# A change to a kernel

A Trainium2 kernel in raw Bass. Each change is traced through the code before it is run; then its result is given, and at the end why.

## The inputs

The reference program's inputs, by name, type and shape:

~~~text
x: float32 [32, 32, 256]
ctx_768: float32 [32, 257, 192]
L0_xattn_Wq: float32 [256, 1024]
L0_xattn_Wk: float32 [192, 1024]
L0_xattn_Wv: float32 [192, 1024]
L0_xattn_Wo: float32 [1024, 256]
L0_xattn_bo: float32 [256]
L0_attn_W_qkv: float32 [256, 768]
L0_attn_b_qkv: float32 [768]
L0_attn_W_out: float32 [256, 256]
L0_attn_b_out: float32 [256]
L0_attn_rel_bias: float32 [513, 16]
L0_ffn_w_gate: float32 [704, 256]
L0_ffn_w_up: float32 [704, 256]
L0_ffn_w_down: float32 [256, 704]
L1_xattn_Wq: float32 [256, 256]
L1_xattn_bq: float32 [256]
L1_xattn_Wk: float32 [192, 256]
L1_xattn_bk: float32 [256]
L1_xattn_Wv: float32 [192, 256]
L1_xattn_bv: float32 [256]
L1_xattn_Wo: float32 [256, 256]
L1_xattn_bo: float32 [256]
L1_attn_Wq: float32 [256, 256]
L1_attn_Wk: float32 [256, 256]
L1_attn_Wv: float32 [256, 256]
L1_attn_gamma: float32 [1]
L1_ffn_W: float32 [256, 256]
L1_ffn_b: float32 [256]
L1_ffn_V_r: float32 [256, 32]
L1_ffn_C: float32 [256, 32]
L2_xattn_w_q: float32 [256, 1024]
L2_xattn_w_k: float32 [192, 1024]
L2_xattn_w_v: float32 [192, 1024]
L2_xattn_w_o: float32 [1024, 256]
L2_xattn_b_o: float32 [256]
L2_attn_key_w: float32 [256, 256]
L2_attn_key_b: float32 [256]
L2_attn_vq_w: float32 [512, 256]
L2_attn_out_w: float32 [256, 256]
L2_attn_out_b: float32 [256]
L2_ffn_gate_w: float32 [256, 8]
L2_ffn_gate_b: float32 [8]
L2_ffn_w1: float32 [8, 256, 1024]
L2_ffn_b1: float32 [8, 1024]
L2_ffn_w2: float32 [8, 1024, 256]
L2_ffn_b2: float32 [8, 256]
L3_xattn_ln1_g: float32 [256]
L3_xattn_ln1_b: float32 [256]
L3_xattn_ln2_g: float32 [192]
L3_xattn_ln2_b: float32 [192]
L3_xattn_Wq: float32 [256, 256]
L3_xattn_bq: float32 [256]
L3_xattn_Wk: float32 [192, 256]
L3_xattn_bk: float32 [256]
L3_xattn_Wv: float32 [192, 256]
L3_xattn_bv: float32 [256]
L3_xattn_Wo: float32 [256, 256]
L3_xattn_bo: float32 [256]
L3_attn_Wq: float32 [256, 256]
L3_attn_bq: float32 [256]
L3_attn_Wk: float32 [256, 256]
L3_attn_bk: float32 [256]
L3_attn_Wv: float32 [256, 256]
L3_attn_bv: float32 [256]
L3_attn_Wo: float32 [256, 256]
L3_attn_bo: float32 [256]
L3_ffn_Wg: float32 [256, 8]
L3_ffn_bg: float32 [8]
L3_ffn_W1: float32 [8, 256, 1024]
L3_ffn_b1: float32 [8, 1024]
L3_ffn_W2: float32 [8, 1024, 256]
L3_ffn_b2: float32 [8, 256]
~~~

## The kernel

This version passes the check below. Parts that the changes do not touch are left out, as marked.

~~~python
from contextlib import ExitStack
import numpy as np
import concourse.bass as bass
from concourse import mybir
ALU = mybir.AluOpType
ACT = mybir.ActivationFunctionType
F32 = mybir.dt.float32
F32R = mybir.dt.float32r
U32 = mybir.dt.uint32
BF16 = mybir.dt.bfloat16
AX = mybir.AxisListType
P = 128
BATCH, SEQ, D = 32, 32, 256
TOKENS = BATCH * SEQ
TILES = TOKENS // P
PER_TILE = P // SEQ
CD = D // P
# ... lines 18 to 30 left out
        self.bank = [ctx.enter_context(nc.psum_tensor(f"bank{i}", [P, 512], F32)) for i in range(8)]
class Stage:
    def __init__(self, core, ctx, name):
        self.core, self.ctx, self.name, self.sems = core, ctx, name, []
# ... lines 35 to 40 left out
    def sem(self, name):
        self.sems.append(self.core.nc.alloc_semaphore(f"{self.name}_{name}"))
        return self.sems[-1]
class Chain:
    def __init__(self, eng, sem, start=0):
        self.eng, self.sem, self.n, self.start = eng, sem, 0, start
# ... lines 47 to 52 left out
    def __init__(self, st, twice=False, xn=None):
        self.core, self.twice = st.core, twice
# ... lines 55 to 102 left out
        core = self.core
# ... lines 104 to 111 left out
        core = self.core
# ... lines 113 to 117 left out
def stage_low_rank(core):
    nc, d = core.nc, core.dram
    LOADS = 4
    with ExitStack() as ctx:
        st = Stage(core, ctx, "lowrank")
# ... lines 123 to 134 left out
        x_done = st.sem("x_done")
# ... lines 136 to 150 left out
        def _(pe):
# ... lines 152 to 156 left out
            for t in range(TILES):
                if t % 4 == 0:
                    pe.wait_ge(ln.xnT_ready, CD * (t // 4 + 1))
                if t >= 4:
                    pe.wait_ge(x_done, t - 3)
# ... lines 162 to 170 left out
        def _(dve):
# ... lines 172 to 178 left out
            for t in range(TILES):
                dve.wait_ge(y_done, t + 1)
                dve.wait_ge(b_added, t + 1)
                nc.vector.tensor_tensor(core.x[:, t, :], core.x[:, t, :], core.bank[4 + t % 4][:, 0:D],
                                        ALU.add).then_inc(x_done, 1)
def stage_wide_attention(core, name, wq, wk, wv, wo, bo, first):
    nc, d = core.nc, core.dram
    HEADS, GROUP, HD = 16, 4, 64
# ... lines 187 to 189 left out
    INNER = HEADS * HD
    QCH = INNER // P
    QM = QCH // 2
    SCALE = HD ** -0.5
    GROUPS = HEADS // GROUP
    UNITS = PER_TILE * GROUPS
    ALL = TILES * UNITS
    RING, PAIRS = 4, 3
    EXP, NORM, TURN, PV, OUT = 1, 2, 3, 6, 6
# ... lines 199 to 205 stand in the diff
        st = Stage(core, ctx, name)
        ln = Norm(st)
        wq_s = st.sb("wq", [P, CD, INNER])
# ... lines 209 to 211 left out
        wv1, wv2 = st.sb("wv1", [P, INNER]), st.sb("wv2", [P, INNER])
# ... lines 213 to 220 left out
        qk1 = [st.sb(f"qk1_{n}", [P, 2, GROUPS, PER_TILE, P], F32R) for n in ("hi", "lo")]
        qk2 = st.sb("qk2", [P, 2, GROUPS, PER_TILE, P], F32R)
# ... lines 223 to 227 left out
        oT = [st.sb(f"oT{n}", [P, GROUPS * GROUP, PER_TILE, SEQ]) for n in (1, 2)]
        aT = st.sb("aT", [P, QCH, P])
        wq_loaded, wk_loaded = st.sem("wq_loaded"), st.sem("wk_loaded")
        wv_loaded, wo_loaded = st.sem("wv_loaded"), st.sem("wo_loaded")
# ... lines 232 to 238 left out
        m0_filled, m1_filled, m2_filled = st.sem("m0_filled"), st.sem("m1_filled"), st.sem("m2_filled")
        start_filled = st.sem("start_filled")
        q0_ready, q1_ready = st.sem("q0_ready"), st.sem("q1_ready")
        qk_hi_ready, qk_ready = st.sem("qk_hi_ready"), st.sem("qk_ready")
        scores_done, negmax_ready = st.sem("scores_done"), st.sem("negmax_ready")
        probs_ready, rsum_ready, norm_ready = st.sem("probs_ready"), st.sem("rsum_ready"), st.sem("norm_ready")
# ... lines 245 to 253 stand in the diff
            return {0: 0, 1: 1, 4: 2}[n] if j == 0 else M_START + (j - 1) * M_FILLS + n
        def fold_banks(j, g):
            return START[g] if j == 0 else (M0, M1)
        def folds(j, g, odd):
            return (j * GROUPS + g) * 2 + odd
        def group_of(g, odd):
            return g // 2 * 2 + odd
        def by_batch(bank):
            return bank.rearrange("p (h b q) -> p b h q", h=GROUP, q=SEQ)
        def unit_of(n):
            return n // UNITS, n % UNITS // GROUPS, n % GROUPS
# ... lines 265 to 275 left out
        def _(sp):
# ... lines 277 to 306 left out
            sp.dma_start(wv1[:], wv[0:P]).then_inc(wv_loaded, 16)
            for k in range(2):
                sp.dma_start(wv2[k * C2:(k + 1) * C2], wv[P:CTX]).then_inc(wv_loaded, 16)
# ... lines 310 to 317 left out
            else:
                for n in range(PER_TILE, BATCH):
                    sp.wait_ge(oT_ready, n // PER_TILE * UNITS + (n % PER_TILE + 1) * GROUPS - UNITS)
                    load_parts(n)
        @block.gpsimd
        def _(pool):
# ... lines 324 to 326 left out
            def split(n, piece):
# ... lines 328 to 331 left out
                if piece == 0:
                    pool.wait_ge(T_loaded[b], (i + 1) * 48)
                    if i:
                        pool.wait_ge(oT_ready, (i - 1) * UNITS + (b + 1) * GROUPS)
# ... lines 336 to 368 left out
        def _(pe):
            def queries(j, m, chunks):
                bank, filled = [(M0, m0_filled), (M1, m1_filled)][m]
                if j and chunks[0] == 0:
                    pe.wait_ge(qk_ready, folds(j - 1, GROUPS - 1, m) + 1)
                for k in chunks:
                    ch = m * QM + k
                    for c in range(CD):
                        mm = nc.tensor.matmul(bank[:, k * P:(k + 1) * P], wq_s[:, c, ch * P:(ch + 1) * P],
                                              core.xnT[:, c, j * P:(j + 1) * P], start=(c == 0), stop=(c == CD - 1))
                if chunks[-1] == QM - 1:
                    mm.then_inc(filled, 1)
            def to_context(j, g):
                if g == 0:
                    pe.wait_ge(wk_loaded, 16)
                    pe.wait_ge(q0_ready, j + 1)
                    pe.wait_ge(q1_ready, j + 1)
                elif j:
# ... lines 387 to 392 stand in the diff
                        r = slice(odd * P // 2, (odd + 1) * P // 2)
                        mm = nc.tensor.matmul(bank[:, k * P:(k + 1) * P], wk_s[r, h // 2, g % 2 * P:(g % 2 + 1) * P], qT[r, h // 2, :],
                                              start=True, stop=True, tile_position=(odd * P // 2, 0))
                        if k == GROUP - 1:
                            mm.then_inc(start_filled if bank is not M0 and bank is not M1 else [m0_filled, m1_filled][odd], 1)
            def scores(n):
                j, b, G = unit_of(n)
                if b == 0:
                    pe.wait_ge(qk_ready, folds(j, G // 2 * 2 + 1, G % 2) + 1)
                if G == 0:
                    T_ready(pe, j, b)
                if n >= 2:
                    pe.wait_ge(probs_ready, n - 1)
                elif G == 0:
                    pe.wait_ge(qk_ready, folds(0, 1, 1) + 1)
                out = SB[n % 2][:, 0:KE]
                unit = lambda qk: qk[:, j % 2, G, b, :]
                part = lambda k, c: ctxT[:, b, k, c, :]
                nc.tensor.matmul(out, unit(qk1[0]), part(0, 0), start=True, stop=False)
                nc.tensor.matmul(out, unit(qk1[0]), part(1, 0), start=False, stop=False)
                nc.tensor.matmul(out, unit(qk1[1]), part(0, 0), start=False, stop=False)
                nc.tensor.matmul(out, unit(qk2), part(0, 1), start=False, stop=False)
                nc.tensor.matmul(out, unit(qk2), part(1, 1), start=False, stop=True).then_inc(scores_done, 1)
# ... lines 416 to 422 left out
            def probs_ctx(n):
                j, b, G = unit_of(n)
                pe.wait_ge(probsT_ready, n + 1)
                if n >= 3:
                    pe.wait_ge(oT_ready, n - 1)
                else:
                    pe.wait_ge(qk_ready, folds(0, 2, 0) + 1)
# ... lines 430 to 435 left out
                    nc.tensor.matmul(OB[:, 0:2 * P], first_hi(c), lo[:, c], start=False, stop=False)
                    nc.tensor.matmul(OB[:, 0:2 * P], first_lo(c), hi[:, c], start=False, stop=(c == 1))
                for c in range(2):
# ... lines 439 to 462 stand in the diff
                    pe.wait_ge(aT_ready, j * 2 + 2)
                for c in chunks:
                    mm = nc.tensor.matmul(M2[:, 0:D], aT[:, c, :], wo_s[:, c, :], start=(c == 0), stop=(c == QCH - 1))
                if chunks[-1] == QCH - 1:
                    mm.then_inc(m2_filled, 1)
# ... lines 468 to 470 left out
            for m in range(2):
                queries(0, m, range(QM))
            ln.pe(pe, 1)
            pe.wait_ge(ln.xnT_ready, 2 * CD)
            for g in range(GROUPS):
                to_context(0, g)
            for t in range(ALL + UNITS):
# ... lines 478 to 495 stand in the diff
        def _(act):
            def queries(j):
                act.wait_ge(m0_filled, m_fill(j, 0) + 1)
                nc.scalar.mul(qT[:, 0:QM, :].rearrange("p k n -> p (k n)"), M0, SCALE).then_inc(q0_ready, 1)
# ... lines 500 to 504 left out
            def fold_hi(j, g, odd):
                folded(act, j, g, odd)
                to = (qk2 if g % 2 else qk1[0])[:, j % 2, group_of(g, odd)].rearrange("p b (h q) -> p b h q", q=SEQ)
                nc.scalar.copy(to, by_batch(fold_banks(j, g)[odd])).then_inc(qk_hi_ready, 1)
            def exp(n):
# ... lines 510 to 512 left out
                nc.scalar.activation(probs[:, n % RING, :], SB[n % 2][:, 0:KV], ACT.Exp, bias=negmax[:, n % RING:n % RING + 1],
# ... lines 514 to 517 left out
            def probsT_hi(n):
                act.wait_ge(turned, n + 1)
                if n >= 2 * PAIRS:
                    act.wait_ge(pv_done, n // 2 - PAIRS + 1)
# ... lines 522 to 529 stand in the diff
            for g in range(GROUPS):
                for odd in range(2):
                    fold_hi(0, g, odd)
            for t in range(ALL + UNITS):
                j, s = divmod(t, UNITS)
                ahead, behind = j + 1 < TILES, j > 0
                if 0 <= t - EXP < ALL:
                    exp(t - EXP)
                if ahead and s - 1 in FOLD:
                    fold_hi(j + 1, FOLD.index(s - 1), 1)
                if 0 <= t - NORM < ALL:
                    normalise(t - NORM)
                if 0 <= t - TURN < ALL:
# ... lines 543 to 550 stand in the diff
        def _(dve):
            def queries(j):
                dve.wait_ge(m1_filled, m_fill(j, 0) + 1)
                nc.vector.tensor_scalar(qT[:, QM:QCH, :].rearrange("p k n -> p (k n)"), M1, SCALE, None, ALU.mult).then_inc(q1_ready, 1)
            def fold_lo(j, g, odd):
                dve.wait_ge(qk_hi_ready, folds(j, g, odd) + 1)
                at = lambda qk, r: qk[r, j % 2, group_of(g, odd)].rearrange("p b (h q) -> p b h q", q=SEQ)
# ... lines 558 to 563 left out
                nc.vector.tensor_tensor(lo, by_batch(fold_banks(j, g)[odd][r, :]), hi, ALU.subtract).then_inc(qk_ready, 1)
# ... lines 565 to 574 left out
            def out(n):
                j, b, G = unit_of(n)
                heads = slice((G - 1) * GROUP, (G + 1) * GROUP)
                by_head = lambda a: a.rearrange("p (h q) -> p h q", q=SEQ)
                dve.wait_ge(pv_done, n // 2 + 1)
                if n == 1:
                    dve.wait_ge(last_loaded, 16)
                for k in range(2):
# ... lines 583 to 589 stand in the diff
            for g in range(GROUPS):
                for odd in range(2):
                    fold_lo(0, g, odd)
            for t in range(ALL + UNITS):
                j, s = divmod(t, UNITS)
                ahead, behind = j + 1 < TILES, j > 0
                if ahead and s - 1 in FOLD:
                    fold_lo(j + 1, FOLD.index(s - 1), 0)
                if t < ALL:
                    largest(t)
                if 0 <= t - EXP < ALL:
                    sums(t - EXP)
                if ahead and s - 1 in FOLD:
                    fold_lo(j + 1, FOLD.index(s - 1), 1)
                if 0 <= t - TURN < ALL:
                    probsT_lo(t - TURN)
                if 0 <= t - OUT < ALL and (t - OUT) % 2:
# ... lines 607 to 609 left out
                if t == UNITS - 1:
                    dve.wait_ge(bo_added, TILES)
                if behind and s == UNITS - 1:
                    add(j - 1)
def stage_clipped_attention(core, name, wq, wk, wv, wo, bo, bq, bk, bv, clamp):
    nc, d = core.nc, core.dram
    HEADS, GROUP, HD = 16, 4, 16
# ... lines 617 to 619 left out
    HPC = P // HD
    STRIP = 32
    SHARE = STRIP // HD
    SCALE = HD ** -0.5
    GROUPS = HEADS // GROUP
    UNITS = PER_TILE * GROUPS
    ALL = TILES * UNITS
# ... lines 627 to 633 stand in the diff
        ln = Norm(st)
        wq_s = st.sb("wq", [P, CD, D])
        wo_s = st.sb("wo", [P, CD, D])
# ... lines 637 to 639 left out
        wv1, wv2 = st.sb("wv1", [P, HEADS, STRIP]), st.sb("wv2", [P, HEADS, STRIP])
        bq_s, bk_s, bv_s = [st.sb(n, [P, CD]) for n in ("bq", "bk", "bv")]
        bq_now = st.sb("bq_now", [P, CD])
        own = st.sb("own", [P, HPC])
# ... lines 644 to 656 left out
        oT = [st.sb(f"oT{n}", [P, HEADS, PER_TILE, SEQ]) for n in (1, 2)]
        aT = st.sb("aT", [P, CD, P])
        wq_loaded, wk_loaded = st.sem("wq_loaded"), st.sem("wk_loaded")
        wv_loaded, wo_loaded = st.sem("wv_loaded"), st.sem("wo_loaded")
# ... lines 661 to 667 left out
        m2_filled = st.sem("m2_filled")
# ... lines 669 to 672 left out
        pv_done, oT_ready = st.sem("pv_done"), st.sem("oT_ready")
        aT_ready, x_done = st.sem("aT_ready"), st.sem("x_done")
        banks = [b[:, :] for b in core.bank]
        SB, TB, (OB, QB, KB, M2) = banks[0:2], banks[2:4], banks[4:8]
# ... lines 677 to 682 left out
        def _(sp):
# ... lines 684 to 703 left out
            sp.dma_start(wv1[:, :, :], wv[0:P]).then_inc(wv_loaded, 16)
            for k in range(2):
                sp.dma_start(wv2[k * C2:(k + 1) * C2], wv[P:CTX]).then_inc(wv_loaded, 16)
            sp.dma_start(bv_s[:, :], bv).then_inc(wv_loaded, 16)
            sp.dma_start(wo_s[:, :, :], wo.rearrange("(c p) n -> p c n", p=P)).then_inc(wo_loaded, 16)
            for n in range(PER_TILE, BATCH):
                sp.wait_ge(k_done, (n - PER_TILE + 1) * CD)
                load_T(n)
                sp.wait_ge(pv_done, (n - PER_TILE + 1) * GROUPS // 2)
                load_N(n)
        @block.gpsimd
        def _(pool):
# ... lines 716 to 721 left out
            def spread(j, i):
                b, c, part = i // 4, i // 2 % 2, i % 2
# ... lines 724 to 755 left out
        def _(pe):
            def queries(j):
                pe.wait_ge(wq_loaded, 32)
                if j:
                    pe.wait_ge(qs_ready, j * CD)
                for k in range(CD):
                    for c in range(CD):
                        mm = nc.tensor.matmul(QB[:, k * P:(k + 1) * P], wq_s[:, c, k * P:(k + 1) * P], core.xnT[:, c, j * P:(j + 1) * P],
                                              start=(c == 0), stop=(c == CD - 1))
                mm.then_inc(q_done, 1)
# ... lines 766 to 779 left out
            def scores(n):
                j, b, G = unit_of(n)
                c = G // 2
                if G == 0:
                    pe.wait_ge(blocks_ready, j * BLOCKS + (b + 1) * 4)
                pe.wait_ge(k_ready, n // GROUPS * CD + c + 1)
                if n >= 2:
                    pe.wait_ge(clamp_done, n - 1)
                out = SB[n % 2][:, 0:KE]
                hi, lo = [q_blocks[:, j % 2, c, part, b, G % 2 * P:(G % 2 + 1) * P] for part in range(2)]
                k_hi, k_lo = [kT[:, n // GROUPS % 2, c, part, :] for part in range(2)]
                nc.tensor.matmul(out, hi, k_hi, start=True, stop=False)
                nc.tensor.matmul(out, hi, k_lo, start=False, stop=False)
                nc.tensor.matmul(out, lo, k_hi, start=False, stop=True).then_inc(scores_done, 1)
# ... lines 794 to 800 left out
            def probs_ctx(n):
                j, b, G = unit_of(n)
                pe.wait_ge(probsT_ready, n + 1)
                if n >= 3:
                    pe.wait_ge(oT_ready, n - 1)
# ... lines 806 to 811 left out
                    nc.tensor.matmul(OB[:, 0:2 * P], first_hi(c), lo[:, c], start=False, stop=False)
                    nc.tensor.matmul(OB[:, 0:2 * P], first_lo(c), hi[:, c], start=False, stop=(c == 1))
                for c in range(2):
# ... lines 815 to 834 stand in the diff
                pe.wait_ge(aT_ready, j * 2 + 2)
                for c in range(CD):
                    mm = nc.tensor.matmul(M2[:, 0:D], aT[:, c, :], wo_s[:, c, :], start=(c == 0), stop=(c == CD - 1))
                mm.then_inc(m2_filled, 1)
# ... lines 839 to 842 left out
            queries(0)
            ln.pe(pe, 1)
            pe.wait_ge(ln.xnT_ready, 2 * CD)
            for t in range(ALL + UNITS):
# ... lines 847 to 863 stand in the diff
        def _(act):
            def queries(j):
                act.wait_ge(q_done, j + 1)
                if j >= 2:
                    act.wait_ge(blocks_ready, (j - 1) * BLOCKS)
                for c in range(CD):
                    nc.scalar.activation(qs[:, j % 2, c, :], QB[:, c * P:(c + 1) * P], ACT.Identity, bias=bq_now[:, c:c + 1],
                                         scale=SCALE).then_inc(qs_ready, 1)
            def key_hi(n, c):
                act.wait_ge(k_done, n * CD + c + 1)
                nc.scalar.activation(kT[:, n % 2, c, 0, :], KB[:, 0:KE], ACT.Identity, bias=bk_s[:, c:c + 1]).then_inc(k_hi_ready, 1)
            def exp(n):
# ... lines 876 to 878 left out
                nc.scalar.activation(probs[:, n % RING, :], clamped[:, n % 2, :], ACT.Exp, bias=negmax[:, n % RING:n % RING + 1],
                                     accum_out=psum[:, n % RING:n % RING + 1]).then_inc(probs_ready, 1)
            def probsT_hi(n):
# ... lines 882 to 884 left out
                nc.scalar.copy(probsT[0][:, n // 2 % PAIRS, :, n % 2, :], TB[n % 2][:, 0:2 * P].rearrange("p (c n) -> p c n", c=2)).then_inc(
                    probsT_hi_ready, 1)
            def out(n):
                j, b, G = unit_of(n)
                heads = slice((G - 1) * GROUP, (G + 1) * GROUP)
                by_head = lambda a: a.rearrange("p (h q) -> p h q", q=SEQ)
                act.wait_ge(pv_done, n // 2 + 1)
                if n == 1:
                    act.wait_ge(last_loaded, 16)
                for k in range(2):
# ... lines 895 to 902 stand in the diff
            nc.scalar.mul(bq_now[:, :], bq_s[:, :], SCALE).then_inc(bq_ready, 1)
            for c in range(CD):
                key_hi(0, c)
            ln.act(act, 0)
            act.wait_ge(bq_ready, 1)
            queries(0)
            ln.act(act, 1)
            for t in range(ALL + UNITS):
                j, s = divmod(t, UNITS)
                if t == 0:
                    act.wait_ge(wv_loaded, 64)
                if 0 <= t - EXP < ALL:
                    exp(t - EXP)
                if t < ALL and key_step(t):
                    key_hi(*key_step(t))
                if 0 <= t - TURN < ALL:
# ... lines 919 to 926 stand in the diff
        def _(dve):
            def key_weight_lo():
                dve.wait_ge(wk_hi_ready, 1)
# ... lines 930 to 944 left out
                nc.vector.reciprocal(rsum[:, n % RING:n % RING + 1], psum[:, n % RING:n % RING + 1]).then_inc(rsum_ready, 1)
            def probsT_lo(n):
                dve.wait_ge(probsT_hi_ready, n + 1)
# ... lines 948 to 954 stand in the diff
                for c in range(CD):
                    key_lo(0, c)
            ln.dve(dve, [start])
            for t in range(ALL + UNITS):
                j, s = divmod(t, UNITS)
                if t < ALL:
                    largest(t)
                if 0 <= t - EXP < ALL:
                    sums(t - EXP)
                if t < ALL and key_step(t):
                    key_lo(*key_step(t))
                if 0 <= t - TURN < ALL:
                    probsT_lo(t - TURN)
                if t == UNITS - 1:
                    dve.wait_ge(bo_added, TILES)
                if j and s == ADD:
# ... lines 971 to 983 left out
def stage_attn0(core):
    nc, d = core.nc, core.dram
    HEADS, HD = 16, 16
    HPC = P // HD
# ... lines 988 to 990 left out
    SOFT, SUM, TURN, WO, ADD = 1, 2, 3, 4, 5
    with ExitStack() as ctx:
        st = Stage(core, ctx, "attn0")
# ... lines 994 to 1011 left out
        oT = st.sb("oT", [P, 2, CD, P])
        loaded = st.sem("loaded")
        qk_done, qk_ready = st.sem("qk_done"), st.sem("qk_ready")
# ... lines 1015 to 1026 left out
        oT_ready = st.sem("oT_ready")
        y_done = st.sem("y_done")
        x_done = st.sem("x_done")
        bo_added = st.sem("bo_added")
        steps = st.sem("dve_steps")
        bank = [b[:, :] for b in core.bank]
# ... lines 1033 to 1048 left out
        def _(pool):
# ... lines 1050 to 1056 left out
            for s in range(TILES + SUM):
                if s < TILES:
                    t = s
                    pool.wait_ge(qk_ready, 4 if t < 4 else 8)
# ... lines 1061 to 1077 left out
        def _(pe):
            ln.pe(pe)
            pe.wait_ge(loaded, 16 * LOADS)
            for n in range(2):
                pe.wait_ge(ln.xnT_ready, CD * (n + 1))
                for f in range(4):
                    k = 4 * n + f
                    if k >= 2:
                        pe.wait_ge(qk_ready, k - 1)
# ... lines 1087 to 1096 left out
            pe.wait_ge(qk_ready, 8)
            pe.wait_ge(v_ready, 8)
            for s in range(TILES + WO):
# ... lines 1100 to 1111 left out
                if TURN <= s < TILES + TURN:
                    t = s - TURN
                    pe.wait_ge(probsT_ready, t + 1)
                    if t >= 2:
                        pe.wait_ge(oT_ready, t - 1)
                    for h in range(HEADS):
                        r = h % HPC // PAIR * PAIR * HD
                        mm = nc.tensor.matmul(bank[2 + t % 2][r:r + PAIR * HD, h // HPC * P:(h // HPC + 1) * P], v[:, t, h, :],
                                              probsT[:, t % 2, h, :], start=(h % PAIR == 0), stop=(h % PAIR == PAIR - 1),
                                              tile_position=(0, r))
                    mm.then_inc(pv_done, 1)
                if s >= WO:
                    t = s - WO
                    pe.wait_ge(oT_ready, t + 1)
                    if t >= 2:
                        pe.wait_ge(x_done, t - 1)
# ... lines 1128 to 1132 left out
        def _(act):
# ... lines 1134 to 1142 left out
            for s in range(SOFT, TILES + TURN):
# ... lines 1144 to 1149 left out
                if s >= TURN:
# ... lines 1151 to 1154 left out
                    for c in range(CD):
                        done = nc.scalar.activation(oT[:, t % 2, c, :], bank[2 + t % 2][:, c * P:(c + 1) * P], ACT.Identity,
                                                    bias=b_cols[:, 2 * CD + c:2 * CD + c + 1])
                    done.then_inc(oT_ready, 1)
        @block.vector
        def _(dve):
# ... lines 1161 to 1164 left out
            for k in range(8):
# ... lines 1166 to 1168 left out
                nc.vector.tensor_scalar(to, bank[4 + k % 2], b_cols[:, f:f + 1], SCALE if f < 2 else 1.0,
                                        ALU.add, ALU.mult).then_inc(qk_ready, 1)
            dve.wait_ge(qk_ready, 8)
            dve.wait_ge(probsT_zero, 1)
            for s in range(TILES + ADD):
# ... lines 1174 to 1203 left out
                if s >= ADD:
                    t = s - ADD
                    dve.wait_ge(y_done, t + 1)
                    nc.vector.tensor_tensor(core.x[:, t, :], core.x[:, t, :], bank[6 + t % 2][:, 0:D], ALU.add).then_inc(x_done, 1)
def stage_one_head(core, name, wq, wk, wv, wo, b_qkv, bo, gamma, ew=None):
    nc, d = core.nc, core.dram
    soft_theta = gamma is None
    with ExitStack() as ctx:
        st = Stage(core, ctx, name)
# ... lines 1213 to 1224 left out
        qk_done, qk_ready = st.sem("qk_done"), st.sem("qk_ready")
# ... lines 1226 to 1232 left out
        x_done = st.sem("x_done")
        steps = st.sem("dve_steps")
        if soft_theta:
# ... lines 1236 to 1238 left out
            o, oT = st.sb("o", [P, 2, D]), st.sb("oT", [P, 2, CD, P])
            tanh_ready, o_ready, o_turned = st.sem("tanh_ready"), st.sem("o_ready"), st.sem("o_turned")
            oT_ready, y_done, bo_added = st.sem("oT_ready"), st.sem("y_done"), st.sem("bo_added")
# ... lines 1242 to 1246 left out
        bank = [b[:, :] for b in core.bank]
        S = bank[0][:, 0:TILES * SEQ]
# ... lines 1249 to 1273 left out
        def _(pe):
            ln.pe(pe)
            pe.wait_ge(loaded, 16 * LOADS)
            for n in range(2):
                pe.wait_ge(ln.xnT_ready, CD * (n + 1))
                for f in range(4):
                    k = 4 * n + f
                    if k >= 2:
                        pe.wait_ge(qk_ready, k - 1)
# ... lines 1283 to 1293 left out
            pe.wait_ge(qk_ready, 8)
# ... lines 1295 to 1303 left out
            for s in range(TILES + (2 if soft_theta else 0)):
                if s < TILES:
                    t = s
                    if t >= 2:
                        pe.wait_ge(o_ready if soft_theta else x_done, t - 1)
                    nc.tensor.matmul(bank[2 + t % 2][:, 0:D], probsT[:, t, :], v[:, t, :], start=True, stop=True).then_inc(pv_done, 1)
                if soft_theta and 1 <= s <= TILES:
                    t = s - 1
                    pe.wait_ge(o_ready, t + 1)
                    if t >= 2:
                        pe.wait_ge(oT_ready, t - 1)
# ... lines 1315 to 1317 left out
                if soft_theta and s >= 2:
                    t = s - 2
                    pe.wait_ge(oT_ready, t + 1)
                    if t >= 2:
                        pe.wait_ge(x_done, t - 1)
# ... lines 1323 to 1327 left out
        def _(act):
            ln.act(act)
            for t in range(TILES):
                act.wait_ge(v_done, t + 1)
                nc.scalar.copy(v[:, t, :], bank[6 + t % 2][:, 0:D]).then_inc(v_ready, 1)
# ... lines 1333 to 1339 left out
            if soft_theta:
                for t in range(TILES):
# ... lines 1342 to 1344 left out
                    for c in range(CD):
                        done = nc.scalar.activation(oT[:, t % 2, c, :], bank[4 + t % 2][:, c * P:(c + 1) * P], ACT.Identity,
                                                    bias=b_s[:, 2 * CD + c:2 * CD + c + 1])
                    done.then_inc(oT_ready, 1)
        @block.vector
        def _(dve):
# ... lines 1351 to 1353 left out
            for k in range(8):
# ... lines 1355 to 1357 left out
                if soft_theta:
                    nc.vector.tensor_scalar(to, bank[4 + k % 2], b_s[:, f:f + 1], None, ALU.add).then_inc(qk_ready, 1)
                else:
                    nc.vector.tensor_copy(to, bank[4 + k % 2]).then_inc(qk_ready, 1)
# ... lines 1362 to 1382 left out
            if not soft_theta:
                step(nc.vector.tensor_scalar(rgamma[:, :], rsum[:, :], gamma_s[:, 0:1], None, ALU.mult))
                dve.wait_ge(x_plus_ready, 1)
                for t in range(TILES):
                    dve.wait_ge(pv_done, t + 1)
                    nc.vector.scalar_tensor_tensor(core.x[:, t, :], bank[2 + t % 2][:, 0:D], rgamma[:, t:t + 1], x_plus[:, t, :],
                                                   ALU.mult, ALU.add).then_inc(x_done, 1)
                return
            dve.wait_ge(bo_added, TILES)
            for s in range(TILES + 2):
# ... lines 1393 to 1398 left out
                if s >= 2:
                    t = s - 2
                    dve.wait_ge(y_done, t + 1)
                    nc.vector.tensor_tensor(core.x[:, t, :], core.x[:, t, :], bank[6 + t % 2][:, 0:D], ALU.add).then_inc(x_done, 1)
# ... lines 1403 to 1409 left out
class Fp4:
# ... lines 1411 to 1426 left out
    def act(self, act, item, n):
# ... lines 1428 to 1430 left out
        self.nc.scalar.activation(low, mag, ACT.Relu, bias=1.0, scale=-1.0).then_inc(self.below, 1)
        act.wait_ge(self.below, item + 1)
        self.nc.scalar.activation(low, low, ACT.Identity, bias=self.c[:, 0:1]).then_inc(self.low_ready, 1)
# ... lines 1434 to 1462 left out
def stage_fp4_ffn(core):
# ... lines 1464 to 1471 left out
    with ExitStack() as ctx:
        st = Stage(core, ctx, "fp4")
# ... lines 1474 to 1495 left out
        y_done, x_done = st.sem("y_done"), st.sem("x_done")
        steps = st.sem("dve_steps")
        bank = [b[:, :] for b in core.bank]
# ... lines 1499 to 1532 left out
        def _(pe):
# ... lines 1534 to 1544 left out
            for s in range(TILES + 3):
# ... lines 1546 to 1564 left out
                if s >= 3:
                    t = s - 3
                    pe.wait_ge(hT_ready, 2 * (t + 1))
                    if t >= 2:
                        pe.wait_ge(x_done, t - 1)
# ... lines 1570 to 1575 left out
        def _(act):
# ... lines 1577 to 1586 left out
            for n, (sources, to, rows) in enumerate(jobs):
# ... lines 1588 to 1590 left out
                nc.scalar.copy(to, bank[6 + n % 2][0:rows, 0:len(sources) * P]).then_inc(turned_ready, 1)
            for s in range(TILES + 2):
# ... lines 1593 to 1604 left out
                if s >= 2:
# ... lines 1606 to 1609 left out
                    nc.scalar.copy(hT[:, t % 2, 0:4, :], bank[5].rearrange("p (k n) -> p k n", k=4)).then_inc(hT_ready, 1)
# ... lines 1611 to 1615 left out
        def _(dve):
# ... lines 1617 to 1628 left out
            for s in range(TILES + 4):
# ... lines 1630 to 1641 left out
                if s >= 4:
# ... lines 1643 to 1645 left out
                    nc.vector.tensor_tensor(core.x[:, t, :], core.x[:, t, :], yb, ALU.add).then_inc(x_done, 1)
def stage_scan(core, cw):
    nc, d = core.nc, core.dram
    HD = 16
# ... lines 1650 to 1658 left out
    with ExitStack() as ctx:
        st = Stage(core, ctx, "scan")
# ... lines 1661 to 1690 left out
        y_done, x_done = st.sem("y_done"), st.sem("x_done")
        bank = [b[:, :] for b in core.bank]
        SPREAD, SUM = [bank[0:2], bank[2:4], bank[4:6]], bank[6:8]
# ... lines 1694 to 1730 left out
        def _(pe):
# ... lines 1732 to 1753 left out
            def gather_in(k):
# ... lines 1755 to 1759 left out
                if k == 3 * HD:
                    pe.wait_ge(x_done, len(OUT))
                pe.wait_ge(product_ready, k + 1)
                nc.tensor.matmul(SUM[i % 2], gather[:, e, :], product[:, k % RING, :], start=(e == 0),
                                 stop=(e == HD - 1)).then_inc(gathered, 1)
# ... lines 1765 to 1768 left out
            def project(t, y):
                for c in range(CD):
                    mm = nc.tensor.matmul(y[:, 0:D], hT[:, c, t * P:(t + 1) * P], wo[:, c, :], start=(c == 0), stop=(c == CD - 1))
                mm.then_inc(y_done, 1)
# ... lines 1773 to 1857 left out
        self.core, self.E, self.wg_dram, self.bg_dram, self.logits = st.core, experts, wg, bg, logits
# ... lines 1859 to 1864 left out
        self.top, self.index = st.sb("gate_top", [P, TILES, 8]), st.sb("gate_index", [P, TILES, 8], U32)
# ... lines 1866 to 1874 left out
        core, nc = self.core, self.core.nc
# ... lines 1876 to 1916 left out
        self.core, self.d = core, d
# ... lines 1918 to 1944 left out
class TopTwo:
    LOWEST = -1e30
    def __init__(self, st, experts, wg, bg, logits):
        self.core, self.E, self.wg_dram, self.bg_dram, self.logits = st.core, experts, wg, bg, logits
# ... lines 1949 to 1953 left out
        self.index = st.sb("gate_index", [P, 2, TILES])
# ... lines 1955 to 1973 left out
        core, nc, E = self.core, self.core.nc, self.E
# ... lines 1975 to 1982 left out
    def rank(self, pe, h, out):
# ... lines 1984 to 1989 left out
        behind = range(1, first + 4)
# ... lines 1991 to 2028 left out
def stage_moe_capacity(core, cw):
# ... lines 2030 to 2033 left out
    with ExitStack() as ctx:
        st = Stage(core, ctx, "moecap")
# ... lines 2036 to 2038 left out
        bank = [b[:, :] for b in core.bank]
        UP, XT, YT, YO, XD = bank[0:4], bank[4], bank[5], bank[6], bank[7]
# ... lines 2041 to 2222 left out
        def _(dve):
# ... lines 2224 to 2260 left out
            def results(n):
# ... lines 2262 to 2264 left out
                for c in range(CD):
                    bias = nc.vector.tensor_scalar(yT[:, n % 2, c, :], YT[:, c * CAPACITY:(c + 1) * CAPACITY], b2[:, n, c:c + 1], None, ALU.add)
# ... lines 2267 to 2290 left out
        self.core, self.d = core, d
# ... lines 2292 to 2304 left out
def stage_moe(core, ew):
# ... lines 2306 to 2310 left out
    with ExitStack() as ctx:
        st = Stage(core, ctx, "moe")
        xk = [st.sb(f"x{k}", [P, TILES, D + 1]) for k in range(TOP)]
        ln = Norm(st, xn=xk[0][:, :, 0:D])
        bank = [b[:, :] for b in core.bank]
# ... lines 2316 to 2324 left out
        before = st.sb("before", [P, TILES + 1, E])
# ... lines 2326 to 2469 left out
        def _(act):
# ... lines 2471 to 2486 left out
            def gelu(n):
# ... lines 2488 to 2490 left out
                for f in range(FCH):
# ... lines 2492 to 2494 left out
                    nc.scalar.activation(hT[:, n % 2, f, :], H[n % 2][k][:, c * P:(c + 1) * P], ACT.Gelu,
                                         bias=b1_now[:, n % 2, f:f + 1]).then_inc(gelu_done, 1)
# ... lines 2497 to 2580 left out
def stage_xattn3(core):
# ... lines 2582 to 2590 left out
    with ExitStack() as ctx:
        st = Stage(core, ctx, "xattn3")
# ... lines 2593 to 2596 left out
        wv1, wv2 = st.sb("wv1", [P, D]), st.sb("wv2", [C2, D])
# ... lines 2598 to 2618 left out
        aT = st.sb("aT", [P, CD, P])
# ... lines 2620 to 2628 left out
        q_done, qT_ready, qk_done, qk_ready = st.sem("q_done"), st.sem("qT_ready"), st.sem("qk_done"), st.sem("qk_ready")
# ... lines 2630 to 2632 left out
        o_turned, oT_ready = st.sem("o_turned"), st.sem("oT_ready")
        a_done, aT_ready = st.sem("a_done"), st.sem("aT_ready")
        y_done, x_done = st.sem("y_done"), st.sem("x_done")
        bo_added = st.sem("bo_added")
        bank = [b[:, :] for b in core.bank]
# ... lines 2638 to 2704 left out
        def _(pe):
# ... lines 2706 to 2721 left out
            def queries(i):
                pe.wait_ge(qT_ready, (i + 1) * CD)
                pe.wait_ge(qk_ready, (i + 1) * 2)
                for j in range(CD):
                    for c in range(CD):
                        mm = nc.tensor.matmul(Q[:, j * P:(j + 1) * P], wq[:, c, j * P:(j + 1) * P], xT[:, c, bass.ds(i * P, P)],
                                              start=(c == 0), stop=(c == CD - 1))
                mm.then_inc(q_done, 1)
# ... lines 2730 to 2742 left out
            def scores(i, z):
                pe.wait_ge(qk_ready, (i + 2) * 2)
                pe.wait_ge(nT_ready, (i + 1) * PER_TILE * 2 + 4)
                pe.wait_ge(probs_ready, i + 1)
                for b in range(PER_TILE):
                    r = slice(b * SEQ, (b + 1) * SEQ)
                    nc.tensor.matmul(SCORES[r, 0:KV], qk1[:, z, r], nT1[:, z, b, 0:KV], start=True, stop=False, tile_position=(0, b * SEQ))
                    mm = nc.tensor.matmul(SCORES[r, 0:KV], qk2[:, z, r], nT2[:, z, b, 0:KV], start=False, stop=True, tile_position=(0, b * SEQ))
                mm.then_inc(scores_done, 1)
            scores(0, 0)
            def project(i):
                pe.wait_ge(aT_ready, (i + 1) * CD)
                for c in range(CD):
                    mm = nc.tensor.matmul(WORK[:, 0:D], aT[:, c, :], wo[:, c, :], start=(c == 0), stop=(c == CD - 1))
                mm.then_inc(y_done, 1)
# ... lines 2758 to 2795 left out
        def _(act):
# ... lines 2797 to 2822 left out
            def tile(i, z, q):
# ... lines 2824 to 2838 left out
                for c in range(CD):
                    act.wait_ge(a_done, i + 1)
                    nc.scalar.activation(aT[:, c, :], WORK[:, c * P:(c + 1) * P], ACT.Identity,
                                         bias=cols[:, 2 * CD + c:2 * CD + c + 1]).then_inc(aT_ready, 1)
            every_tile(act, tile)
        @block.vector
        def _(dve):
# ... lines 2846 to 2878 left out
            def queries(i):
                dve.wait_ge(q_done, i + 1)
                for j in range(CD):
                    nc.vector.tensor_scalar(qT[:, j, :], Q[:, j * P:(j + 1) * P], cols[:, j:j + 1], SCALE, ALU.add,
                                            ALU.mult).then_inc(qT_ready, 1)
# ... lines 2884 to 2931 left out
        core = Core(nc, ctx, dram)
# ... lines 2933 to 2942 left out
        core.out = out
# ... lines 2944 to 2953 left out
def kernel(**inputs):
# ... lines 2955 to 2972 left out
    HEADS, HD = 16, 16
# ... lines 2974 to 3013 left out
~~~

## The check

Each version is built for the chip and then run in the instruction-level simulator with its race detector on. The run must end, and the outputs must be finite and agree with the reference within bounds. A version can fail by a data race, a semaphore race, a deadlock, NaN or inf, wrong values, a read of memory that it has not written, or a refusal by the build. The simulator fills memory that was never written with NaN and refuses most reads of bytes that still belong to an earlier tile. The race detector takes semaphore waits and drains, with what follows from them, as order. Queue order serves between TensorE's matmuls and transposes, except in the row-tile case below; on another engine it does not order a compute instruction's write after an earlier compute instruction's read, whatever the distance. It also counts as data races, when nothing orders them, two engines on one PSUM bank and 32-partition quadrant, reads included; two matmuls from different row tiles of one tiling mode into one bank and quadrant; and two Pool instructions in which different Q7 cores both read or both write the same 16 partitions, the cores being counted from each operand's start partition. A wait on an engine's compute instruction covers its earlier compute instructions. Most reads of SBUF or PSUM bytes last written under another tensor's name are refused, padding included.

## Change 1, to the kernel above

~~~diff
--- before.py
+++ after.py
@@ -199,7 +199,7 @@
     SPLIT = 10
     PIECES = 4
     FOLD = (4, 10, 12, 14)
-    VALUES = (6, 7, 8, 9)
+    VALUES, TAKE = 7, 8
     PROJECT = {11: range(0, 3), 13: range(3, 6), 15: range(6, 8)}
     M_FILLS, M_START = 1 + GROUPS, 3
     with ExitStack() as ctx:
@@ -245,9 +245,10 @@
         turned = st.sem("turned")
         probsT_hi_ready, probsT_ready = st.sem("probsT_hi_ready"), st.sem("probsT_ready")
         pv_done, oT_ready = st.sem("pv_done"), st.sem("oT_ready")
-        aT_ready, x_done = st.sem("aT_ready"), st.sem("x_done")
+        values_done, aT_ready, x_done = st.sem("values_done"), st.sem("aT_ready"), st.sem("x_done")
         banks = [b[:, :] for b in core.bank]
         SB, TB, (OB, M0, M1, M2) = banks[0:2], banks[2:4], banks[4:8]
+        VALUE_BANKS = (M2, M0)
         START = [(M0, M1), (SB[0], SB[1]), (OB, M2), (M0, M1)]
         block = ctx.enter_context(nc.Block())
         def m_fill(j, n):
@@ -387,6 +388,8 @@
                     pe.wait_ge(qk_ready, folds(j, g - 1, 1) + 1)
                 elif g == 3:
                     pe.wait_ge(qk_ready, folds(0, 0, 1) + 1)
+                if g == 1 and j >= 2:
+                    pe.wait_ge(aT_ready, (j - 1) * 2)
                 for k in range(GROUP):
                     for odd, bank in enumerate(fold_banks(j, g)):
                         h = g // 2 * 8 + odd + 2 * k
@@ -439,24 +442,22 @@
                     nc.tensor.matmul(OB[:, 2 * P:4 * P], second(c), hi[:, c], start=(c == 0), stop=False)
                     mm = nc.tensor.matmul(OB[:, 2 * P:4 * P], second(c), lo[:, c], start=False, stop=(c == 1))
                 mm.then_inc(pv_done, 1)
-            def values(j, part):
-                m = part // 2
-                if part == 0:
-                    pe.wait_ge(wv_loaded, 48)
-                    pe.wait_ge(oT_ready, (j + 1) * UNITS)
-                    if j:
-                        pe.wait_ge(x_done, j)
-                elif part == 2:
-                    pe.wait_ge(aT_ready, j * 2 + 1)
-                for k in range(part % 2 * 2, part % 2 * 2 + 2):
-                    for v, o in [(wv1, oT[0]), (wv2, oT[1])]:
-                        for c in range(2):
-                            h = (m * QM + k) * 2 + c
-                            mm = nc.tensor.matmul(M2[c * HD:(c + 1) * HD, k * P:(k + 1) * P], v[:, h * HD:(h + 1) * HD],
-                                                  o[:, group_of(h // 8 * 2, h % 2) * GROUP + h % 8 // 2],
-                                                  start=(v is wv1), stop=(v is wv2), tile_position=(0, c * HD))
-                if part % 2:
-                    mm.then_inc(m2_filled, 1)
+            def values(j):
+                pe.wait_ge(wv_loaded, 48)
+                pe.wait_ge(oT_ready, (j + 1) * UNITS)
+                if j:
+                    pe.wait_ge(x_done, j)
+                for m, bank in enumerate(VALUE_BANKS):
+                    if m:
+                        pe.wait_ge(qk_ready, folds(j + 2, 0, 0) + 1 if j + 2 < TILES else folds(TILES - 1, GROUPS - 1, 0) + 1)
+                    for k in range(QM):
+                        for v, o in [(wv1, oT[0]), (wv2, oT[1])]:
+                            for c in range(2):
+                                h = (m * QM + k) * 2 + c
+                                mm = nc.tensor.matmul(bank[c * HD:(c + 1) * HD, k * P:(k + 1) * P], v[:, h * HD:(h + 1) * HD],
+                                                      o[:, group_of(h // 8 * 2, h % 2) * GROUP + h % 8 // 2],
+                                                      start=(v is wv1), stop=(v is wv2), tile_position=(0, c * HD))
+                    mm.then_inc(values_done, 1)
             def project(j, chunks):
                 if chunks[0] == 0:
                     pe.wait_ge(wo_loaded, 16)
@@ -478,18 +479,18 @@
                 j, s = divmod(t, UNITS)
                 if 0 <= t - TURN < ALL:
                     turn_probs(t - TURN)
-                if t < ALL:
-                    scores(t)
                 if j + 1 < TILES:
                     if s < 4:
                         queries(j + 1, s // 2, range(s % 2 * 2, s % 2 * 2 + 2))
                     if s in FOLD:
                         to_context(j + 1, FOLD.index(s))
                 if j:
-                    if s in VALUES:
-                        values(j - 1, VALUES.index(s))
+                    if s == VALUES:
+                        values(j - 1)
                     if s in PROJECT:
                         project(j - 1, PROJECT[s])
+                if t < ALL:
+                    scores(t)
                 if 0 <= t - PV < ALL and (t - PV) % 2:
                     probs_ctx(t - PV)
         @block.scalar
@@ -522,8 +523,8 @@
                 nc.scalar.copy(probsT[0][:, n // 2 % PAIRS, :, n % 2, :], TB[n % 2][:, 0:2 * P].rearrange("p (c n) -> p c n", c=2)).then_inc(
                     probsT_hi_ready, 1)
             def values(j, m):
-                act.wait_ge(m2_filled, j * 3 + m + 1)
-                nc.scalar.copy(aT[:, m * QM:(m + 1) * QM, :].rearrange("p k n -> p (k n)"), M2).then_inc(aT_ready, 1)
+                act.wait_ge(values_done, j * 2 + m + 1)
+                nc.scalar.copy(aT[:, m * QM:(m + 1) * QM, :].rearrange("p k n -> p (k n)"), VALUE_BANKS[m]).then_inc(aT_ready, 1)
             ln.act(act, 0)
             queries(0)
             ln.act(act, 1)
@@ -543,8 +544,9 @@
                     probsT_hi(t - TURN)
                 if ahead and s == 1:
                     queries(j + 1)
-                if behind and s in (7, 9):
-                    values(j - 1, (s - 7) // 2)
+                if behind and s == TAKE:
+                    for m in range(2):
+                        values(j - 1, m)
                 if ahead and s in FOLD:
                     fold_hi(j + 1, FOLD.index(s), 0)
         @block.vector
@@ -583,7 +585,7 @@
                     nc.vector.tensor_scalar(oT[k][:, heads, b, :], by_head(OB[:, k * 2 * P:(k + 1) * 2 * P]),
                                             last[:, k, j * PER_TILE + b:j * PER_TILE + b + 1], None, ALU.add).then_inc(oT_ready, 1)
             def add(j):
-                dve.wait_ge(m2_filled, j * 3 + 3)
+                dve.wait_ge(m2_filled, j + 1)
                 nc.vector.tensor_tensor(core.x[:, j, :], core.x[:, j, :], M2[:, 0:D], ALU.add).then_inc(x_done, 1)
             ln.dve(dve)
             queries(0)
@@ -627,7 +629,7 @@
     RING, PAIRS = 4, 3
     EXP, NORM, TURN, PV, OUT = 1, 2, 4, 6, 6
     Q_STEP, Q_TAKE, Q_SPLIT, BLOCKS_AT = 1, 2, 3, 4
-    VALUES, TAKE, PROJECT, ADD = (6, 8), (7, 9), 10, 11
+    VALUES, TAKE, PROJECT, ADD = 7, 8, 10, 11
     BLOCKS = PER_TILE * CD * 2
     with ExitStack() as ctx:
         st = Stage(core, ctx, name)
@@ -815,20 +817,18 @@
                     nc.tensor.matmul(OB[:, 2 * P:4 * P], second(c), hi[:, c], start=(c == 0), stop=False)
                     mm = nc.tensor.matmul(OB[:, 2 * P:4 * P], second(c), lo[:, c], start=False, stop=(c == 1))
                 mm.then_inc(pv_done, 1)
-            def values(j, m):
-                if m == 0:
-                    pe.wait_ge(wv_loaded, 64)
-                    pe.wait_ge(oT_ready, (j + 1) * UNITS)
-                    if j:
-                        pe.wait_ge(x_done, j)
-                else:
-                    pe.wait_ge(aT_ready, j * 2 + 1)
-                for i in range(SHARE):
-                    for v, o in [(wv1, oT[0]), (wv2, oT[1])]:
-                        for c in range(0, P, STRIP):
-                            h = m * HPC + c // HD + i
-                            mm = nc.tensor.matmul(M2[c:c + STRIP, 0:P], v[:, h, :], o[:, h, :, :], start=(i == 0 and v is wv1),
-                                                  stop=(i == SHARE - 1 and v is wv2), tile_position=(0, c))
+            def values(j):
+                pe.wait_ge(wv_loaded, 64)
+                pe.wait_ge(oT_ready, (j + 1) * UNITS)
+                if j:
+                    pe.wait_ge(x_done, j)
+                for m in range(CD):
+                    for i in range(SHARE):
+                        for v, o in [(wv1, oT[0]), (wv2, oT[1])]:
+                            for c in range(0, P, STRIP):
+                                h = m * HPC + c // HD + i
+                                mm = nc.tensor.matmul(M2[c:c + STRIP, m * P:(m + 1) * P], v[:, h, :], o[:, h, :, :],
+                                                      start=(i == 0 and v is wv1), stop=(i == SHARE - 1 and v is wv2), tile_position=(0, c))
                 mm.then_inc(m2_filled, 1)
             def project(j):
                 pe.wait_ge(wo_loaded, 16)
@@ -847,17 +847,17 @@
                 j, s = divmod(t, UNITS)
                 if 0 <= t - TURN < ALL:
                     turn_probs(t - TURN)
+                if j + 1 < TILES and s == Q_STEP:
+                    queries(j + 1)
+                if j:
+                    if s == VALUES:
+                        values(j - 1)
+                    if s == PROJECT:
+                        project(j - 1)
                 if t < ALL:
                     scores(t)
                     if key_step(t):
                         keys(*key_step(t))
-                if j + 1 < TILES and s == Q_STEP:
-                    queries(j + 1)
-                if j:
-                    if s in VALUES:
-                        values(j - 1, VALUES.index(s))
-                    if s == PROJECT:
-                        project(j - 1)
                 if 0 <= t - PV < ALL and (t - PV) % 2:
                     probs_ctx(t - PV)
         @block.scalar
@@ -895,8 +895,8 @@
                     nc.scalar.activation(oT[k][:, heads, b, :], by_head(OB[:, k * 2 * P:(k + 1) * 2 * P]), ACT.Identity,
                                          bias=last[:, k, j * PER_TILE + b:j * PER_TILE + b + 1]).then_inc(oT_ready, 1)
             def values(j, m):
-                act.wait_ge(m2_filled, j * 3 + m + 1)
-                nc.scalar.activation(aT[:, m, :], M2[:, 0:P], ACT.Identity, bias=bv_s[:, m:m + 1]).then_inc(aT_ready, 1)
+                act.wait_ge(m2_filled, j * 2 + 1)
+                nc.scalar.activation(aT[:, m, :], M2[:, m * P:(m + 1) * P], ACT.Identity, bias=bv_s[:, m:m + 1]).then_inc(aT_ready, 1)
             act.wait_ge(wk_loaded, 64)
             nc.scalar.copy(wk_hi[:, :, :], wk_s[:, :, :]).then_inc(wk_hi_ready, 1)
             act.wait_ge(wq_loaded, 32)
@@ -919,8 +919,9 @@
                     probsT_hi(t - TURN)
                 if j + 1 < TILES and s == Q_TAKE:
                     queries(j + 1)
-                if j and s in TAKE:
-                    values(j - 1, TAKE.index(s))
+                if j and s == TAKE:
+                    for m in range(CD):
+                        values(j - 1, m)
                 if 0 <= t - OUT < ALL and (t - OUT) % 2:
                     out(t - OUT)
         @block.vector
@@ -948,7 +949,7 @@
                 hi, lo = [x[:, n // 2 % PAIRS, :, n % 2, :] for x in probsT]
                 nc.vector.tensor_tensor(lo, TB[n % 2][:, 0:2 * P].rearrange("p (c n) -> p c n", c=2), hi, ALU.subtract).then_inc(probsT_ready, 1)
             def add(j):
-                dve.wait_ge(m2_filled, j * 3 + 3)
+                dve.wait_ge(m2_filled, j * 2 + 2)
                 nc.vector.tensor_tensor(core.x[:, j, :], core.x[:, j, :], M2[:, 0:D], ALU.add).then_inc(x_done, 1)
             def start():
                 key_weight_lo()
~~~

### Trace

1. Inventory, in diff order.
 - Wide: `VALUES, TAKE = 7, 8` replaces the four-step tuple.
 - New semaphore `values_done`; `VALUE_BANKS = (M2, M0)`, which are banks 7 and 5.
 - `to_context`: extra wait on `aT_ready` for g == 1, j >= 2.
 - `values(j)`: one call, first half into M2, second into M0, two increments of `values_done`.
 - PE loop: `scores(t)` moves behind queries, to_context, values and project.
 - ACT `values`: waits on `values_done`, reads `VALUE_BANKS[m]`; both halves at s == 8.
 - DVE `add`: `m2_filled` threshold goes from 3j+3 to j+1.
 - Clipped: `VALUES, TAKE = 7, 8`; `values(j)` fills both 128-column halves of M2 with one increment; PE order changed; ACT thresholds 2j+1, both at s == 8; `add` 2j+2.

2. Constants: TILES = 8, PER_TILE = 4, UNITS = 16, ALL = 128, QM = 4, CD = 2. Loops run t = 0..143, so j reaches 8.

3. Wide counts. `values` raises `values_done` once per m, two per tile; ACT waits `j * 2 + m + 1`. For tile 0 that is 1 and 2, for tile 7 it is 15 and 16, the total. The old 3 per tile on `m2_filled` was two value halves plus project; only project's `mm.then_inc(m2_filled, 1)` remains, so `j + 1` is right. START fills of M2 go to `start_filled`, not `m2_filled`. Every increment comes from PE, in order.

4. Can `values` write M0 while a fold still reads it? At outer j, `values(j-1)` runs at s = 7 and to_context(j+1, 0) filled M0 at s = 4. The wait is `folds(j + 1, 0, 0) + 1`. For j = 1 that is (2·4+0)·2+1 = 17, the even fold, which reads `fold_banks(...)[0]` = M0. DVE's fold_lo first waits `qk_hi_ready`, so `qk_ready` covers ACT's read too. For outer j = 7 and 8 the other arm gives folds(7,3,0)+1 = 63 of 64, the last even fold of M0. That closes both arms.

5. Can something overwrite M0 before ACT copies the second half? The next writer is to_context(j+1, 1) at s = 10; its new line waits `(j - 1) * 2` with its own j, hence 2j in outer terms. At outer j = 1 that is 2, exactly the two copies of tile 0. Context j = 1 runs at outer j = 0 with no values pending, so `j >= 2` skips correctly. Later queries follow project's `pe.wait_ge(aT_ready, j * 2 + 2)` on PE. Tile 7's M0 write follows project(6), which waited for 14. No gap remains.

6. M2. The first half waits `x_done` >= j, so add(j-1) has read it. project(j-1) starts at s = 11 after both copies. For tile 0, START's (OB, M2) folds have counts 5 and 6; queries(1, 0) waits 7 on PE beforehand. Ordered.

7. aT: may ACT overwrite it under project? ACT waits `values_done`, raised by matmuls behind project(j-1) on PE, and a wait on an engine's compute instruction covers its earlier compute instructions.

8. oT: does a new tile's `out` overwrite rows that values still reads? out(16j+1) at t = 16j+7 waits `pv_done` 8j+1, raised by probs_ctx(16j+1) at the same PE step, behind `values`. All of values' reads are therefore finished. The first needed `oT_ready` is 16j, reached by out(16j-1) at DVE step 16j+5, fed by PE step 16j+5; no cycle.

9. Accumulation. The Trainium skill's PSUM page says a first matmul clears the written bits of the whole bank on the quadrants it touches. Within one k, the c = 0 and c = 1 starts touch quadrants 0-1 and 2-3; k+1 starts only after k stops. Both banks keep that sequence. Values use K = 128 and column tiles at (0, 0) and (0, 64), so no row-tile pair arises; M0's row-tiled to_context writes are separated by the waits of steps 4 and 5.

10. Moving scores: does PE now wait on something that itself needs scores(t)?
 - t = 0: queries(1, 0) waits `qk_ready` 7; DVE and ACT do all eight tile-0 folds before their loops. No cycle.
 - s = 4: to_context(j+1, 0) waits q0_ready and q1_ready j+2. ACT's queries run at s == 1. DVE's step for queries is in lines 607 to 609, left out. M1 is complete at PE s = 3, so DVE step 3 would serve; a DVE step 4 would sit behind largest(4) and form a cycle. The printed lines do not show it.
 - s = 7: values needs DVE step 5 for `oT_ready` and for the fold. DVE largest(5) needs only PE step 5.
 - s = 10: aT_ready needs ACT step 8, whose exp(16j+7) needs scores of PE step 7, already issued.
 - s = 12: folds(j+1,1,1) is DVE step 11 after largest(11), which PE step 11 supplies. s = 14 is alike.
 - s = 0, 2: folds of g = 3 end at DVE step 15 of the previous tile.

11. Clipped PSUM. Half m = 0 is complete before m = 1 starts in columns 128-255, so cleared bits cost nothing. `mm.then_inc(m2_filled, 1)` stands outside the m loop: values gives 2j+1, project 2j+2. ACT's two reads both wait 2j+1, and project waits `aT_ready` 2j+2 before writing M2 again. add waits 2j+2 and `x_done` guards the next values. All 128 partitions of both halves are written: four strips, two heads, two context parts.

12. Clipped ordering. out(16j+1) on ACT waits pv_done behind values at PE s = 7, so oT is safe. values needs `oT_ready` 16j from ACT step 5, which needs PE step 5's probs_ctx. queries(j+1) at s = 1 waits qs_ready of the previous tile. project at s = 10 needs ACT step 8, whose exp input was scored at PE step 7. scores and keys keep their relative order.

13. Operands: M0 is [128, 512] fp32 like M2, so the ACT copy shape of 4 × 128 matches; PE and ACT may both reach PSUM. `VALUE_BANKS` is set before the closures run. No SBUF buffer is added.

14. Weighing: no fault was found in the printed lines. The riskiest new access is the second half in M0, closed by the `qk_ready` wait before it and `pe.wait_ge(aT_ready, (j - 1) * 2)` after it. The remaining doubt is the unseen DVE queries step against the moved scores. The version should pass.

Verdict before the run: it passes the check (chance of passing: 88 in 100).

### Result

The version passed the check. It also gave the right result on a Trainium2 chip.

## Why change 1 passed

A near version failed with a data race:

~~~text
RaceCondition: Single-core race (core 0)
WRITE(xattn0_oT1) without proper synchronization with prior op READ(xattn0_oT1) which is PE instruction #391, but this WRITE is only synchronized with PE instructions through #388.
Prior Instruction I-1296 :  PE Matmult wait:S[xattn0_oT_ready]>=16 out=[dt.float32@bank7_set:[[512, 64], [1, 128]]] in=[dt.float32@xattn0_oT1_set:[[2048, 128], [1, 128]], dt.float32@xattn0_wv1_set:[[1024, 128], [1, 64]]] start_tensor_calc=True stop_tensor_calc=False tile_size=(128, 64) tile_position=(0, 0) 
[cut]
~~~

From that version to this one:

~~~diff
--- before.py
+++ after.py
@@ -200,5 +200,5 @@
     PIECES = 4
     FOLD = (4, 10, 12, 14)
-    VALUES, TAKE = 8, 9
+    VALUES, TAKE = 7, 8
     PROJECT = {11: range(0, 3), 13: range(3, 6), 15: range(6, 8)}
     M_FILLS, M_START = 1 + GROUPS, 3
~~~

The easiest place to break was `oT`, not a PSUM bank. In the wide stage `values(j)` now reads all of `oT` in one step, while DVE's `out` overwrites it for the next tile. The guard that `out` itself has against that is `dve.wait_ge(pv_done, n // 2 + 1)`.

At outer tile 1, `out(17)` waits for `pv_done` 9, raised by `probs_ctx(17)` at PE step s = 7. With `VALUES, TAKE = 7, 8`, PE issues `values(0)` earlier in that same step, so the wait covers its matmuls: a wait on an engine's compute instruction covers its earlier compute instructions.

The near version's 8 puts `values(0)` one step behind that increment. Its message fits: a read of `xattn0_oT1` by a matmul waiting `S[xattn0_oT_ready]>=16`, into bank7, is PE #391, while the write is synchronized only through #388. The message does not name the writer; it is likely `out(17)`, which writes slots 0 to 7 of batch 0, overlapping slot 0 read by head 0.

The old four-part form was safe: slots 0 to 7 were read at steps 6 and 7, and slots 8 to 15 at steps 8 and 9, ahead of `probs_ctx(19)` in step 9. The ordering comes from the code and the checker's wait rule.

The trace in hindsight. Step 8 decided it: `out(16j+1)` waits for `pv_done` 8j+1, raised behind `values` at the same PE step. That is exactly the order the near version loses. Step 14 named the second half in M0 as the riskiest access, while the near run shows the `oT` overwrite; step 8 had already closed that one. Recounted: 17 and 63 for the M0 folds, 2 and 14 for `aT_ready`, 16 for `values_done` in all. Step 10 left the DVE queries step open because its lines are left out; the pass settles that the moved scores make no cycle with it.

To carry over. When a consumer's matmuls are moved between pipeline steps, check which later increment on the same queue the next overwriter of their operand waits for, and that the reads are still issued before that increment.
